# A change to a kernel

A Trainium2 kernel in Tile for eight cores. Each change is traced through the code before it is run; then its result is given, and at the end why.

## The kernel

This version passes the check below.

~~~python
import numpy as np
import concourse.bass as bass
import concourse.tile as tile
from concourse import mybir
from concourse.libnrt import ArmIdentity
from concourse.kernels.custom_comms.operand import get_peer_info
BF = mybir.dt.bfloat16
F32 = mybir.dt.float32
U16 = mybir.dt.uint16
ACT = mybir.ActivationFunctionType
ALU = mybir.AluOpType
POOL = mybir.EngineType.Pool
SP = mybir.EngineType.SP
NARM = 512
Q0 = [0, 9, 18, 27, 36, 45, 54]
QN = [9, 9, 9, 9, 9, 9, 10]
K0 = [0, 8, 17, 26, 35, 44, 53]
GROUPS = [[0, 1, 2, 3], [4, 5, 6]]
STYPE = [0, 1, 1, 1, 1, 1, 2]
SCALE = 32 ** -0.5
BIG = -30000.0
def input_shard_spec():
    return {"x": (("core_a", "core_b", "hbm"), None, None, None)}
def _rel(s, i):
    return min(max(i - 1, 0), 61) - K0[s]
def _mask_tables():
    left = np.zeros((128, 128), np.float32)
    for r in range(9):
        for a in range(11):
            for b in range(11):
                if not (r <= a <= r + 2):
                    left[r, a * 11 + b] = BIG
                if not (r <= b <= r + 2):
                    left[9 + r, a * 11 + b] = BIG
    offs = {}
    cols = []
    o = 0
    for ty, s in ((0, 0), (1, 1), (2, 6)):
        for gi, g in enumerate(GROUPS):
            offs[(ty, gi)] = o
            for blk in g:
                for i in range(Q0[s], Q0[s] + QN[s]):
                    for j in range(Q0[blk], Q0[blk] + QN[blk]):
                        v = np.zeros(32, np.float32)
                        v[_rel(s, i)] = 1.0
                        v[9 + _rel(blk, j)] = 1.0
                        cols.append(v)
                        o += 1
    right = np.stack(cols, axis=1)
    l4 = np.zeros((128, 128), np.float32)
    r4 = np.zeros((128, o), np.float32)
    for g in range(4):
        l4[32 * g:32 * g + 32] = left[:32]
        r4[32 * g:32 * g + 32] = right
    return l4, r4, offs, o
def kernel(tc, ins, outs):
    nc = tc.nc
    I = {k.replace("L0_conv_", ""): v for k, v in ins.items()}
    x2d = I["x"].rearrange("b h w c -> (b h w) c")
    out2d = outs[0].rearrange("b h w c -> (b h w) c")
    l4, r4, moffs, mtot = _mask_tables()
    l4_d = nc.inline_tensor(l4, name="mask_left")
    r4_d = nc.inline_tensor(r4, name="mask_right")
    eye_d = nc.inline_tensor(np.eye(128, dtype=np.float32), name="eye128")
    log2pa = {}
    for k in range(NARM):
        a = ArmIdentity(k, n=NARM)
        log2pa[(a.node_id_4, a.logical)] = a.pa
    from contextlib import ExitStack
    es = ExitStack()
    with es:
        sb = lambda name, bufs: es.enter_context(tc.sbuf_pool(name=name, bufs=bufs))
        es.enter_context(tc.manual_schedule(engines={mybir.EngineType.Activation, mybir.EngineType.PE}))
        cp = sb("const", 1)
        xp = sb("xp", 16)
        hp = sb("hp", 3)
        h2p = sb("h2p", 4)
        qkp = sb("qkp", 2)
        wp_ = sb("wp_", 2)
        vp = sb("vp", 2)
        pp = sb("pp", 2)
        rp = sb("rp", 2)
        tp = sb("tp", 2)
        up = sb("up", 3)
        gp = sb("gp", 4)
        op = sb("op", 2)
        sp = sb("sp", 2)
        psS = es.enter_context(tc.psum_pool(name="psS", bufs=1))
        psO = es.enter_context(tc.psum_pool(name="psO", bufs=1))
        psW = es.enter_context(tc.psum_pool(name="psW", bufs=2))
        S = psS.tile([128, 4, 512], F32, name="S", tag="S")
        xT = [[xp.tile([128, 2, 512], BF, name=f"xT{i}_{j}", tag="xT") for j in range(8)] for i in range(2)]
        def load(img):
            for j in range(8):
                nc.sync.dma_start_transpose(xT[img][j][:], x2d[img * 4096 + j * 512: img * 4096 + (j + 1) * 512, :])
        def const(shape, dt, name):
            return cp.tile(shape, dt, name=name)
        wqkv_raw = gp.tile([128, 2, 768], BF, name="wqkv_raw", tag="G")
        w1_raw = gp.tile([128, 2, 512], BF, name="w1_raw", tag="G")
        wqkv = const([128, 2, 768], BF, "wqkv")
        wp = const([128, 2, 256], BF, "wp")
        w1 = const([128, 2, 512], BF, "w1")
        w2 = const([128, 4, 256], BF, "w2")
        vecs = const([128, 18], BF, "vecs")
        vecf = const([128, 18], F32, "vecf")
        b1c = const([128, 4], BF, "b1c")
        b2b = const([128, 2, 256], BF, "b2b")
        ident = const([128, 128], BF, "ident")
        ml = const([128, 128], BF, "ml")
        mr = const([128, mtot], BF, "mr")
        ones = const([128, 32], BF, "ones")
        qkb = const([128, 2], F32, "qkb")
        pbe = const([128, 2], F32, "pbe")
        b1e = const([128, 4], F32, "b1e")
        vbb = const([128, 2], BF, "vbb")
        SET = "natural_log_exp_and_others"
        def load(img, js):
            for j in js:
                nc.sync.dma_start_transpose(xT[img][j][:], x2d[img * 4096 + j * 512: img * 4096 + (j + 1) * 512, :])
        load(0, range(2))
        nc.scalar.preload_act_table_set(SET)
        with nc.allow_non_contiguous_dma("small vectors"):
            vec = lambda nm, c, n: nc.gpsimd.dma_start(vecs[:, c:c + n], I[nm].rearrange("(m p) -> p m", p=128))
            nc.sync.dma_start(wqkv_raw[:], I["qkv_w"].rearrange("(k p) m -> p k m", p=128))
            vec("n1_w", 0, 2)
            vec("n1_b", 2, 2)
            vec("qkv_b", 8, 6)
            load(0, range(2, 4))
            nc.gpsimd.dma_start(ml[:], l4_d[:])
            nc.gpsimd.dma_start(mr[:], r4_d[:])
            load(0, range(4, 8))
            vec("n2_w", 4, 2)
            vec("n2_b", 6, 2)
            vec("proj_b", 14, 2)
            nc.gpsimd.dma_start(ident[:], eye_d[:])
            nc.sync.dma_start(wp[:], I["proj_w"].rearrange("(k p) m -> p k m", p=128))
            nc.sync.dma_start(w1_raw[:], I["mlp_w1"].rearrange("(k p) m -> p k m", p=128))
            nc.sync.dma_start(w2[:], I["mlp_w2"].rearrange("(k p) m -> p k m", p=128))
            nc.sync.dma_start(b1c[:], I["mlp_b1"].rearrange("(m p) -> p m", p=128))
            for t in range(2):
                nc.sync.dma_start(b2b[:, t, :], I["mlp_b2"][:].partition_broadcast(128))
        load(1, range(8))
        nc.vector.memset(ones[:], 1.0)
        def fold0():
            nc.vector.tensor_copy(vecf[:, 0:4], vecs[:, 0:4])
            nc.vector.tensor_copy(vecf[:, 8:14], vecs[:, 8:14])
            for k in range(2):
                nc.vector.tensor_scalar(wqkv[:, k, :], wqkv_raw[:, k, :], vecf[:, k:k + 1], None, op0=ALU.mult)
        def fold_bias(dst, w, m, src, add):
            pb = psW.tile([128, 512], F32, name="pw", tag="w")
            for k in range(2):
                nc.tensor.matmul(pb[:, 0:1], w[:, k, m * 128:(m + 1) * 128], src[k], start=(k == 0), stop=(k == 1))
            nc.vector.tensor_tensor(dst, pb[:, 0:1], add, op=ALU.add)
        def fold1():
            n1b = [vecs[:, 2 + k:3 + k] for k in range(2)]
            for m in range(2):
                fold_bias(qkb[:, m:m + 1], wqkv_raw, m, n1b, vecf[:, 8 + m:9 + m])
            for m in range(2):
                fold_bias(vbb[:, m:m + 1], wqkv_raw, 4 + m, n1b, vecf[:, 12 + m:13 + m])
        def fold2():
            nc.vector.tensor_copy(vecf[:, 4:8], vecs[:, 4:8])
            nc.vector.tensor_copy(vecf[:, 14:16], vecs[:, 14:16])
            for k in range(2):
                nc.vector.tensor_scalar(w1[:, k, :], w1_raw[:, k, :], vecf[:, 4 + k:5 + k], None, op0=ALU.mult)
            for m in range(2):
                fold_bias(pbe[:, m:m + 1], wp, m, [vbb[:, k:k + 1] for k in range(2)], vecf[:, 14 + m:15 + m])
            for m in range(4):
                fold_bias(b1e[:, m:m + 1], w1_raw, m, [vecs[:, 6 + k:7 + k] for k in range(2)], b1c[:, m:m + 1])
        class Asinh:
            def __init__(self, dst, src, before=None, eng=None):
                self.dst, self.src, self.before = dst, src, before
                self.eng = eng or nc.gpsimd
            def prep(self):
                if self.before:
                    self.before()
                self.u = up.tile([128, 2, 512], F32, name="u", tag="u")
                self.eng.tensor_tensor(self.u[:], self.src[:], self.src[:], op=ALU.mult)
            def p1(self):
                u, x = self.u, self.src
                nc.scalar.activation(u[:], u[:], ACT.Ln, bias=1.0)
                nc.scalar.activation(u[:], u[:], ACT.Exp, scale=0.5)
                sg = tp.tile([128, 2, 512], BF, name="sg", tag="sg")
                nc.vector.tensor_scalar(sg[:].bitcast(U16), x[:].bitcast(U16), 0x7FFF, None, op0=ALU.bitwise_and)
                nc.vector.tensor_tensor(u[:], sg[:], u[:], op=ALU.add)
            def p2(self):
                u, x = self.u, self.src
                sg = tp.tile([128, 2, 512], BF, name="sg", tag="sg")
                d = self.dst
                L = tp.tile([128, 2, 512], BF, name="L", tag="L")
                nc.scalar.activation(L[:], u[:], ACT.Ln)
                nc.vector.tensor_scalar(sg[:].bitcast(U16), x[:].bitcast(U16), 0x8000, 0x3F80, op0=ALU.bitwise_and, op1=ALU.bitwise_or)
                v = lambda t: t[:].rearrange("p k (r c) -> p k r c", c=64)
                self.eng.tensor_tensor(d, v(L), v(sg), op=ALU.mult)
        big = lambda nm: hp.tile([128, 64, 2, 64], BF, name=nm, tag="h")
        h1 = [None, None]
        A = [None, None]
        H2 = {}
        G = {}
        def a1(img, j, eng=None):
            return Asinh(h1[img][:, 8 * j:8 * j + 8].rearrange("p r k c -> p k r c"), xT[img][j], eng=eng)
        def proj(img, j):
            for m in range(2):
                ps = psW.tile([128, 512], F32, name="pw", tag="w")
                for hh in range(2):
                    nc.tensor.matmul(ps[:].rearrange("p (r c) -> p r c", c=64), wp[:, hh, m * 128:(m + 1) * 128],
                                     A[img][:, 8 * j:8 * j + 8, hh, :], start=(hh == 0), stop=(hh == 1))
                xt = xT[img][j]
                nc.vector.scalar_tensor_tensor(xt[:, m, :], ps[:], pbe[:, m:m + 1], xt[:, m, :], op0=ALU.add, op1=ALU.add)
        def a2(img, j):
            H2[img, j] = h = h2p.tile([128, 2, 512], BF, name=f"h2_{img}_{j}", tag="h2")
            return Asinh(h[:].rearrange("p k (r c) -> p k r c", c=64), xT[img][j], before=lambda: proj(img, j))
        def qkv(img, s):
            hv = h1[img]
            Kt = qkp.tile([128, 2, 7, 121], BF, name="Kt", tag="K")
            Qt = qkp.tile([128, 2, 640], BF, name="Qt", tag="Q")
            Vt = vp.tile([128, 7, 256], BF, name="Vt", tag="V")
            Wt = wp_.tile([128, 2, 7, 121], BF, name="Wt", tag="W")
            work = []
            def window(b):
                nc.gpsimd.tensor_copy(Wt[:, :, b, :].rearrange("p k (r c) -> p k r c", c=11),
                                      hv[:, K0[s]:K0[s] + 11, :, K0[b]:K0[b] + 11].rearrange("p r k c -> p k r c"))
            def kproj(hh, b0, nb):
                ps = psW.tile([128, 512], F32, name="pw", tag="w")
                for k in range(2):
                    nc.tensor.matmul(ps[:, :nb * 121], wqkv[:, k, (2 + hh) * 128:(3 + hh) * 128],
                                     Wt[:, k, b0:b0 + nb, :].rearrange("p b t -> p (b t)"), start=(k == 0), stop=(k == 1))
                nc.vector.tensor_copy(Kt[:, hh, b0:b0 + nb, :].rearrange("p b t -> p (b t)"), ps[:, :nb * 121])
            def qproj(hh, r0, nr):
                ps = psW.tile([128, 512], F32, name="pw", tag="w")
                for k in range(2):
                    nc.tensor.matmul(ps[:, :nr * 64].rearrange("p (r c) -> p r c", c=64), wqkv[:, k, hh * 128:(hh + 1) * 128],
                                     hv[:, Q0[s] + r0:Q0[s] + r0 + nr, k, :], start=(k == 0), stop=(k == 1))
                nc.vector.tensor_scalar(Qt[:, hh, r0 * 64:(r0 + nr) * 64], ps[:, :nr * 64], qkb[:, hh:hh + 1], None, op0=ALU.add)
            def vproj(b0, nb):
                ps = psW.tile([128, 512], F32, name="pw", tag="w")
                for b in range(nb):
                    for k in range(2):
                        nc.tensor.matmul(ps[:121, b * 256:(b + 1) * 256], Wt[:, k, b0 + b, :], wqkv[:, k, 512:768], start=(k == 0), stop=(k == 1))
                nc.vector.tensor_copy(Vt[:121, b0:b0 + nb, :], ps[:121, :nb * 256].rearrange("p (b c) -> p b c", b=nb))
            def w4():
                for b in range(7):
                    window(b)
            n2 = QN[s] - 5
            work = [w4,
                    lambda: (qproj(0, 0, 5), qproj(0, 5, n2)),
                    lambda: (qproj(1, 0, 5), qproj(1, 5, n2)),
                    lambda: (kproj(0, 0, 4), kproj(0, 4, 3)),
                    lambda: (vproj(0, 2), vproj(2, 2)),
                    lambda: (vproj(4, 2), vproj(6, 1)),
                    lambda: (kproj(1, 0, 4), kproj(1, 4, 3))]
            return (Qt, Kt, Vt), work
        class HG:
            def __init__(self, img, s, gi, hh, QKV):
                self.img, self.s, self.gi, self.hh = img, s, gi, hh
                self.Qt, self.Kt, self.Vt = QKV
                self.grp = GROUPS[gi]
                self.nr = QN[s]
                self.offs = {}
                o = 0
                for b in self.grp:
                    self.offs[b] = o
                    o += self.nr * QN[b]
                self.n = o
            def scores(self):
                n, nr, hh, offs = self.n, self.nr, self.hh, self.offs
                mo = moffs[(STYPE[self.s], self.gi)]
                Qv = self.Qt[:].rearrange("p h (r c) -> p h r c", c=64)
                for g in range(4):
                    nc.tensor.matmul(S[:121, g, :n], ml[32 * g:32 * g + 18, :121], mr[32 * g:32 * g + 18, mo:mo + n],
                                     start=True, stop=False, tile_position=(32 * g, 0))
                for b in self.grp:
                    w = QN[b]
                    for g in range(4):
                        nc.tensor.matmul(S[:121, g, offs[b]:offs[b] + nr * w],
                                         self.Kt[32 * g:32 * g + 32, hh, b, :],
                                         Qv[32 * g:32 * g + 32, hh, 0:nr, Q0[b]:Q0[b] + w],
                                         start=False, stop=(b == self.grp[-1]), tile_position=(32 * g, 0))
            def exp(self):
                n = self.n
                self.P = P = pp.tile([128, 4, 360], BF, name="P", tag="P")
                nc.scalar.activation(P[:121, :, :n], S[:121, :, :n], ACT.Exp, scale=SCALE)
            def pv(self):
                n, nr, hh, offs, P = self.n, self.nr, self.hh, self.offs, self.P
                self.O = O = psO.tile([128, 512], F32, name="O", tag="O")
                self.D = D = psO.tile([128, 512], F32, name="D", tag="D")
                for g in range(4):
                    nc.tensor.matmul(D[32 * g:32 * g + 32, :n], ones[:121, :32], P[:121, g, :n],
                                     start=True, stop=True, tile_position=(0, 32 * g))
                for b in self.grp:
                    w = QN[b]
                    for g in range(4):
                        nc.tensor.matmul(O[32 * g:32 * g + 32, offs[b]:offs[b] + nr * w],
                                         self.Vt[:121, b, hh * 128 + 32 * g:hh * 128 + 32 * g + 32],
                                         P[:121, g, offs[b]:offs[b] + nr * w],
                                         start=True, stop=True, tile_position=(0, 32 * g))
            def norm(self):
                n, nr, hh, s, O = self.n, self.nr, self.hh, self.s, self.O
                r = rp.tile([128, 360], F32, name="r", tag="r")
                nc.scalar.activation(r[:, :n], self.D[:, :n], ACT.Ln)
                nc.scalar.activation(r[:, :n], r[:, :n], ACT.Exp, scale=-1.0)
                rows = A[self.img][:, Q0[s]:Q0[s] + nr, hh]
                runs = [(0, 4)] if self.gi == 0 else [(4, 2), (6, 1)]
                for b0, nb in runs:
                    w, lo = QN[b0], self.offs[b0]
                    hi = lo + nb * nr * w
                    src = lambda t: t[:, lo:hi].rearrange("p (b r c) -> p b r c", b=nb, c=w)
                    nc.vector.tensor_tensor(rows[:, :, Q0[b0]:Q0[b0] + nb * w].rearrange("p r (b c) -> p b r c", c=w),
                                            src(O), src(r), op=ALU.mult)
        def mlp1(img, j):
            g = gp.tile([128, 4, 512], BF, name="G", tag="G")
            h2 = H2[img, j]
            for m in range(4):
                if m == 1:
                    ps = psO.tile([128, 512], F32, name="O", tag="O")
                elif m == 3:
                    ps = psO.tile([128, 512], F32, name="D", tag="D")
                else:
                    ps = psW.tile([128, 512], F32, name="pw", tag="w")
                for k in range(2):
                    nc.tensor.matmul(ps[:], w1[:, k, m * 128:(m + 1) * 128], h2[:, k, :], start=(k == 0), stop=(k == 1))
                nc.scalar.activation(g[:, m, :], ps[:], ACT.Gelu, bias=b1e[:, m:m + 1])
            G[img, j] = g
        def gelu_batch(img, js):
            nc.scalar.preload_act_table_set("gelu_and_others")
            for j in js:
                mlp1(img, j)
            if max(js) < 7 or img == 0:
                nc.scalar.preload_act_table_set(SET)
        def mlp2(img, j, i):
            g, xt = G[img, j], xT[img][j]
            ps = psW.tile([128, 512], F32, name="pw", tag="w")
            for t in range(2):
                for k in range(4):
                    nc.tensor.matmul(ps[:, t * 256:(t + 1) * 256], g[:, k, i * 256 + t:i * 256 + 256:2], w2[:, k, :], start=(k == 0), stop=False)
                for c in range(2):
                    nc.tensor.matmul(ps[:, t * 256 + c * 128:t * 256 + (c + 1) * 128],
                                     xt[:, c, i * 256 + t:i * 256 + 256:2], ident[:], start=False, stop=(c == 1))
            ot = op.tile([128, 512], BF, name="ot", tag="ot")
            nc.vector.tensor_tensor(ot[:], ps[:], b2b[:].rearrange("p t c -> p (t c)"), op=ALU.add)
            send(img, j * 512 + i * 256, ot)
        def send(img, tok, ot):
            st = sp.tile([128, 7, 512], BF, name="st", tag="st")
            dst = lambda q: out2d[(q * 2 + img) * 4096 + tok:(q * 2 + img) * 4096 + tok + 256, :].rearrange("(p t) c -> p (t c)", t=2)
            with tc.collective(replica_groups=[list(range(8))], shared_outs=[st[:]], sems=1, alternate_barrier_sems=True) as cc:
                sem = cc.sems[0]
                for arm in tc.SwitchCoreId([POOL, SP], n=NARM):
                    r = arm.logical % 8
                    base = arm.logical - r
                    root = log2pa[(arm.node_id_4, base)]
                    if r != 0:
                        pi = get_peer_info(arm.pa, root)
                        cc.remote_dma(st[:, r - 1, :], ot[:], remote_sem=sem, pid=pi.peer_pid,
                                      routing_id=pi.peer_routing_id, dma_engine_mask=pi.peer_dma_mask)
                    else:
                        tot = sum(bin(get_peer_info(log2pa[(arm.node_id_4, base + q)], arm.pa).peer_dma_mask).count("1") for q in range(1, 8))
                        cc.wait_entry_barrier(synchronizes=[st[:]])
                        cc.wait_inc(sem, tot, acquire=[st[:]])
                        nc.sync.dma_start(dst(0), ot[:])
                        for q in range(1, 8):
                            nc.sync.dma_start(dst(q), st[:, q - 1, :])
        class Fill:
            def __init__(self):
                self.todo, self.pend, self.prepped, self.g = [], None, 0, -1
            def add(self, g, make):
                self.todo.append((g, make))
            def prep_next(self):
                if self.prepped == 0 and self.todo and self.todo[0][0] <= self.g:
                    self.todo[0] = (self.todo[0][0], self.todo[0][1]())
                    self.todo[0][1].prep()
                    self.prepped = 1
            def step(self):
                self.prep_next()
                unit = self.todo.pop(0)[1]
                self.prepped = 0
                unit.p1()
                self.prep_next()
                old, self.pend = self.pend, unit
                return old.p2 if old else lambda: None
            def flush(self):
                if self.pend:
                    self.pend.p2()
                self.pend = None
            def run(self, n):
                for _ in range(n):
                    self.step()()
        fill = Fill()
        h1[0] = big("h1_0")
        for j in range(3):
            fill.add(-1, lambda j=j: a1(0, j, nc.vector))
        fill.run(1)
        fold0()
        fold1()
        fill.run(1)
        fill.flush()
        nxt, work = qkv(0, 0)
        for w in work:
            w()
        fill.run(1)
        fill.flush()
        A[0] = big("A0")
        h1[1] = big("h1_1")
        count = {g: 0 for g in range(16)}
        def unit(g, early, f, img, j):
            fill.add(early, lambda: f(img, j))
            count[g] += 1
        for g in range(14):
            if g < 6:
                unit(g, g - 1, a1, (g + 3) // 8, (g + 3) % 8)
            if 5 <= g < 12:
                unit(g, g - 1, a1, 1, g - 4)
            if 1 <= g < 7:
                unit(g, g, a2, 0, g - 1)
            if g == 7:
                unit(g, g, a2, 0, 6)
                unit(g, g, a2, 0, 7)
            if g >= 8:
                unit(g, g, a2, 1, g - 8)
        unit(14, 14, a2, 1, 6)
        unit(15, 14, a2, 1, 7)
        gelu_after = {4: (0, range(0, 4)), 8: (0, range(4, 8)), 11: (1, range(0, 4))}
        prev = None
        cur = [HG(0, 0, gi, hh, nxt) for hh in range(2) for gi in range(2)]
        cur[0].scores()
        pcs = []
        for g in range(14):
            img, s = divmod(g, 7)
            if g == 1:
                fold2()
            if g == 7:
                A[1] = big("A1")
            if g + 1 < 14:
                nxt, work = qkv(*divmod(g + 1, 7))
                work[0]()
                wq = work[1:]
                after = [HG(*divmod(g + 1, 7), gi, hh, nxt) for hh in range(2) for gi in range(2)]
            else:
                wq, after = [], []
            slots = [[], [], [], []]
            n = count[g]
            for i in range(n):
                slots[4 * i // n].append(0)
                slots[(4 * i + 2) // n if n < 3 else (4 * i + 2) // n].append(1)
            quota = -(-len(pcs) // (min([b for b in gelu_after if b >= g], default=13) - g + 1))
            first = 0 if quota > 3 else 1
            p2 = None
            for i in range(4):
                hg = cur[i]
                hg.exp()
                if i < 3:
                    cur[i + 1].scores()
                elif after and g not in gelu_after:
                    after[0].scores()
                if prev:
                    prev.norm()
                if i == 0:
                    fill.g = g
                    fill.prep_next()
                if wq:
                    wq.pop(0)()
                hg.pv()
                prev = hg
                if wq and i < 2:
                    wq.pop(0)()
                for kind in slots[i]:
                    if kind == 0:
                        p2 = fill.step()
                    else:
                        p2()
                if i >= first and pcs and quota > 0:
                    mlp2(*pcs.pop(0))
                    quota -= 1
            if g == 0:
                fill.flush()
            cur = after
            if g in gelu_after:
                prev.norm()
                prev = None
                fill.flush()
                im, js = gelu_after[g]
                gelu_batch(im, js)
                pcs += [(im, j, i) for j in js for i in range(2)]
                after[0].scores()
        prev.norm()
        fill.g = 14
        while pcs:
            mlp2(*pcs.pop(0))
        fill.run(1)
        gelu_batch(1, range(4, 6))
        fill.run(1)
        fill.flush()
        for j in (4, 5):
            for i in range(2):
                mlp2(1, j, i)
        gelu_batch(1, range(6, 8))
        for j in (6, 7):
            for i in range(2):
                mlp2(1, j, i)
~~~

## The check

Each version is built for the chip and then run in the instruction-level simulator with its race detector on. The run must end, and the outputs must be finite and agree with the reference within bounds. A version can fail by a data race, a semaphore race, a deadlock, NaN or inf, wrong values, a read of memory that it has not written, or a refusal by the build. The simulator fills memory that was never written with NaN and refuses most reads of bytes that still belong to an earlier tile. Tile gives a tile its slot at its first write; tiles of one tag take their slots in the order in which the code first writes them, while other ready work may be reordered; a deadlock over slots is found when the kernel is built. The race detector takes semaphore waits and drains, with what follows from them, as order. Queue order serves between TensorE's matmuls and transposes, except in the row-tile case below; on another engine it does not order a compute instruction's write after an earlier compute instruction's read, whatever the distance. It also counts as data races, when nothing orders them, two engines on one PSUM bank and 32-partition quadrant, reads included; two matmuls from different row tiles of one tiling mode into one bank and quadrant; and two Pool instructions in which different Q7 cores both read or both write the same 16 partitions, the cores being counted from each operand's start partition. A wait on an engine's compute instruction covers its earlier compute instructions. Most reads of SBUF or PSUM bytes last written under another tensor's name are refused, padding included.

## Change 1, to the kernel above

~~~diff
--- before.py
+++ after.py
@@ -15,7 +15,6 @@
 Q0 = [0, 9, 18, 27, 36, 45, 54]
 QN = [9, 9, 9, 9, 9, 9, 10]
 K0 = [0, 8, 17, 26, 35, 44, 53]
-GROUPS = [[0, 1, 2, 3], [4, 5, 6]]
 STYPE = [0, 1, 1, 1, 1, 1, 2]
 SCALE = 32 ** -0.5
 BIG = -30000.0
@@ -36,16 +35,15 @@
     cols = []
     o = 0
     for ty, s in ((0, 0), (1, 1), (2, 6)):
-        for gi, g in enumerate(GROUPS):
-            offs[(ty, gi)] = o
-            for blk in g:
-                for i in range(Q0[s], Q0[s] + QN[s]):
-                    for j in range(Q0[blk], Q0[blk] + QN[blk]):
-                        v = np.zeros(32, np.float32)
-                        v[_rel(s, i)] = 1.0
-                        v[9 + _rel(blk, j)] = 1.0
-                        cols.append(v)
-                        o += 1
+        for blk in range(7):
+            offs[(ty, blk)] = o
+            for i in range(Q0[s], Q0[s] + QN[s]):
+                for j in range(Q0[blk], Q0[blk] + QN[blk]):
+                    v = np.zeros(32, np.float32)
+                    v[_rel(s, i)] = 1.0
+                    v[9 + _rel(blk, j)] = 1.0
+                    cols.append(v)
+                    o += 1
     right = np.stack(cols, axis=1)
     l4 = np.zeros((128, 128), np.float32)
     r4 = np.zeros((128, o), np.float32)
@@ -70,7 +68,7 @@
     es = ExitStack()
     with es:
         sb = lambda name, bufs: es.enter_context(tc.sbuf_pool(name=name, bufs=bufs))
-        es.enter_context(tc.manual_schedule(engines={mybir.EngineType.Activation, mybir.EngineType.PE}))
+        es.enter_context(tc.manual_schedule(engines={mybir.EngineType.Activation, mybir.EngineType.PE, mybir.EngineType.DVE}))
         cp = sb("const", 1)
         xp = sb("xp", 16)
         hp = sb("hp", 3)
@@ -78,17 +76,16 @@
         qkp = sb("qkp", 2)
         wp_ = sb("wp_", 2)
         vp = sb("vp", 2)
-        pp = sb("pp", 2)
+        pp = sb("pp", 3)
         rp = sb("rp", 2)
         tp = sb("tp", 2)
         up = sb("up", 3)
         gp = sb("gp", 4)
         op = sb("op", 2)
         sp = sb("sp", 2)
-        psS = es.enter_context(tc.psum_pool(name="psS", bufs=1))
-        psO = es.enter_context(tc.psum_pool(name="psO", bufs=1))
+        psS = es.enter_context(tc.psum_pool(name="psS", bufs=2))
+        psO = es.enter_context(tc.psum_pool(name="psO", bufs=2))
         psW = es.enter_context(tc.psum_pool(name="psW", bufs=2))
-        S = psS.tile([128, 4, 512], F32, name="S", tag="S")
         xT = [[xp.tile([128, 2, 512], BF, name=f"xT{i}_{j}", tag="xT") for j in range(8)] for i in range(2)]
         def load(img):
             for j in range(8):
@@ -120,18 +117,18 @@
         load(0, range(2))
         nc.scalar.preload_act_table_set(SET)
         with nc.allow_non_contiguous_dma("small vectors"):
-            vec = lambda nm, c, n: nc.gpsimd.dma_start(vecs[:, c:c + n], I[nm].rearrange("(m p) -> p m", p=128))
-            nc.sync.dma_start(wqkv_raw[:], I["qkv_w"].rearrange("(k p) m -> p k m", p=128))
-            vec("n1_w", 0, 2)
-            vec("n1_b", 2, 2)
-            vec("qkv_b", 8, 6)
+            vec = lambda nm, c, n, q: q.dma_start(vecs[:, c:c + n], I[nm].rearrange("(m p) -> p m", p=128))
+            nc.scalar.dma_start(wqkv_raw[:], I["qkv_w"].rearrange("(k p) m -> p k m", p=128))
+            vec("n1_w", 0, 2, nc.scalar)
+            vec("n1_b", 2, 2, nc.scalar)
+            vec("qkv_b", 8, 6, nc.scalar)
             load(0, range(2, 4))
             nc.gpsimd.dma_start(ml[:], l4_d[:])
             nc.gpsimd.dma_start(mr[:], r4_d[:])
             load(0, range(4, 8))
-            vec("n2_w", 4, 2)
-            vec("n2_b", 6, 2)
-            vec("proj_b", 14, 2)
+            vec("n2_w", 4, 2, nc.gpsimd)
+            vec("n2_b", 6, 2, nc.gpsimd)
+            vec("proj_b", 14, 2, nc.gpsimd)
             nc.gpsimd.dma_start(ident[:], eye_d[:])
             nc.sync.dma_start(wp[:], I["proj_w"].rearrange("(k p) m -> p k m", p=128))
             nc.sync.dma_start(w1_raw[:], I["mlp_w1"].rearrange("(k p) m -> p k m", p=128))
@@ -181,7 +178,7 @@
                 nc.scalar.activation(u[:], u[:], ACT.Exp, scale=0.5)
                 sg = tp.tile([128, 2, 512], BF, name="sg", tag="sg")
                 nc.vector.tensor_scalar(sg[:].bitcast(U16), x[:].bitcast(U16), 0x7FFF, None, op0=ALU.bitwise_and)
-                nc.vector.tensor_tensor(u[:], sg[:], u[:], op=ALU.add)
+                self.eng.tensor_tensor(u[:], sg[:], u[:], op=ALU.add)
             def p2(self):
                 u, x = self.u, self.src
                 sg = tp.tile([128, 2, 512], BF, name="sg", tag="sg")
@@ -190,7 +187,7 @@
                 nc.scalar.activation(L[:], u[:], ACT.Ln)
                 nc.vector.tensor_scalar(sg[:].bitcast(U16), x[:].bitcast(U16), 0x8000, 0x3F80, op0=ALU.bitwise_and, op1=ALU.bitwise_or)
                 v = lambda t: t[:].rearrange("p k (r c) -> p k r c", c=64)
-                self.eng.tensor_tensor(d, v(L), v(sg), op=ALU.mult)
+                nc.vector.tensor_tensor(d, v(L), v(sg), op=ALU.mult)
         big = lambda nm: hp.tile([128, 64, 2, 64], BF, name=nm, tag="h")
         h1 = [None, None]
         A = [None, None]
@@ -250,70 +247,79 @@
                     lambda: (kproj(1, 0, 4), kproj(1, 4, 3))]
             return (Qt, Kt, Vt), work
         class HG:
-            def __init__(self, img, s, gi, hh, QKV):
-                self.img, self.s, self.gi, self.hh = img, s, gi, hh
+            def __init__(self, img, s, blocks, hhs, QKV):
+                self.img, self.s, self.blocks, self.hhs = img, s, blocks, hhs
                 self.Qt, self.Kt, self.Vt = QKV
-                self.grp = GROUPS[gi]
                 self.nr = QN[s]
-                self.offs = {}
-                o = 0
-                for b in self.grp:
+                self.offs, o = {}, 0
+                for b in blocks:
                     self.offs[b] = o
                     o += self.nr * QN[b]
                 self.n = o
+                self.m = o * 2 * len(hhs)
+            def at(self, t, hh, g, lo, n):
+                if len(self.hhs) == 2:
+                    return t[:121, hh, g * self.n + lo:g * self.n + lo + n]
+                return t[:121, g // 2, (g % 2) * self.n + lo:(g % 2) * self.n + lo + n]
             def scores(self):
-                n, nr, hh, offs = self.n, self.nr, self.hh, self.offs
-                mo = moffs[(STYPE[self.s], self.gi)]
+                n, nr, offs = self.n, self.nr, self.offs
+                mo = moffs[(STYPE[self.s], self.blocks[0])]
                 Qv = self.Qt[:].rearrange("p h (r c) -> p h r c", c=64)
-                for g in range(4):
-                    nc.tensor.matmul(S[:121, g, :n], ml[32 * g:32 * g + 18, :121], mr[32 * g:32 * g + 18, mo:mo + n],
-                                     start=True, stop=False, tile_position=(32 * g, 0))
-                for b in self.grp:
-                    w = QN[b]
+                self.S = S = psS.tile([128, 2, 512], F32, name="S", tag="S")
+                for hh in self.hhs:
                     for g in range(4):
-                        nc.tensor.matmul(S[:121, g, offs[b]:offs[b] + nr * w],
-                                         self.Kt[32 * g:32 * g + 32, hh, b, :],
-                                         Qv[32 * g:32 * g + 32, hh, 0:nr, Q0[b]:Q0[b] + w],
-                                         start=False, stop=(b == self.grp[-1]), tile_position=(32 * g, 0))
+                        nc.tensor.matmul(self.at(S, hh, g, 0, n), ml[32 * g:32 * g + 18, :121], mr[32 * g:32 * g + 18, mo:mo + n],
+                                         start=True, stop=False, tile_position=(32 * g, 0))
+                    for b in self.blocks:
+                        w = QN[b]
+                        for g in range(4):
+                            nc.tensor.matmul(self.at(S, hh, g, offs[b], nr * w),
+                                             self.Kt[32 * g:32 * g + 32, hh, b, :],
+                                             Qv[32 * g:32 * g + 32, hh, 0:nr, Q0[b]:Q0[b] + w],
+                                             start=False, stop=(b == self.blocks[-1]), tile_position=(32 * g, 0))
             def exp(self):
-                n = self.n
-                self.P = P = pp.tile([128, 4, 360], BF, name="P", tag="P")
-                nc.scalar.activation(P[:121, :, :n], S[:121, :, :n], ACT.Exp, scale=SCALE)
+                self.P = P = pp.tile([128, 2, 486], BF, name="P", tag="P")
+                nc.scalar.activation(P[:121, :, :self.m], self.S[:121, :, :self.m], ACT.Exp, scale=SCALE)
             def pv(self):
-                n, nr, hh, offs, P = self.n, self.nr, self.hh, self.offs, self.P
+                n, nr, offs, P = self.n, self.nr, self.offs, self.P
                 self.O = O = psO.tile([128, 512], F32, name="O", tag="O")
-                self.D = D = psO.tile([128, 512], F32, name="D", tag="D")
-                for g in range(4):
-                    nc.tensor.matmul(D[32 * g:32 * g + 32, :n], ones[:121, :32], P[:121, g, :n],
-                                     start=True, stop=True, tile_position=(0, 32 * g))
-                for b in self.grp:
-                    w = QN[b]
+                for e, hh in enumerate(self.hhs):
                     for g in range(4):
-                        nc.tensor.matmul(O[32 * g:32 * g + 32, offs[b]:offs[b] + nr * w],
-                                         self.Vt[:121, b, hh * 128 + 32 * g:hh * 128 + 32 * g + 32],
-                                         P[:121, g, offs[b]:offs[b] + nr * w],
+                        nc.tensor.matmul(O[32 * g:32 * g + 32, 256 + e * n:256 + e * n + n], ones[:121, :32], self.at(P, hh, g, 0, n),
                                          start=True, stop=True, tile_position=(0, 32 * g))
+                for e, hh in enumerate(self.hhs):
+                    for b in self.blocks:
+                        w = QN[b]
+                        for g in range(4):
+                            nc.tensor.matmul(O[32 * g:32 * g + 32, e * n + offs[b]:e * n + offs[b] + nr * w],
+                                             self.Vt[:121, b, hh * 128 + 32 * g:hh * 128 + 32 * g + 32],
+                                             self.at(P, hh, g, offs[b], nr * w),
+                                             start=True, stop=True, tile_position=(0, 32 * g))
             def norm(self):
-                n, nr, hh, s, O = self.n, self.nr, self.hh, self.s, self.O
-                r = rp.tile([128, 360], F32, name="r", tag="r")
-                nc.scalar.activation(r[:, :n], self.D[:, :n], ACT.Ln)
+                n, nr, s, O = self.n * len(self.hhs), self.nr, self.s, self.O
+                r = rp.tile([128, 256], F32, name="r", tag="r")
+                nc.scalar.activation(r[:, :n], O[:, 256:256 + n], ACT.Ln)
                 nc.scalar.activation(r[:, :n], r[:, :n], ACT.Exp, scale=-1.0)
-                rows = A[self.img][:, Q0[s]:Q0[s] + nr, hh]
-                runs = [(0, 4)] if self.gi == 0 else [(4, 2), (6, 1)]
-                for b0, nb in runs:
-                    w, lo = QN[b0], self.offs[b0]
-                    hi = lo + nb * nr * w
-                    src = lambda t: t[:, lo:hi].rearrange("p (b r c) -> p b r c", b=nb, c=w)
-                    nc.vector.tensor_tensor(rows[:, :, Q0[b0]:Q0[b0] + nb * w].rearrange("p r (b c) -> p b r c", c=w),
-                                            src(O), src(r), op=ALU.mult)
+                rows = A[self.img][:, Q0[s]:Q0[s] + nr]
+                b0, w = self.blocks[0], QN[self.blocks[0]]
+                if len(self.hhs) == 2:
+                    dst = rows[:, :, :, Q0[b0]:Q0[b0] + w].rearrange("p r h c -> p h r c")
+                    src = lambda t: t[:, :n].rearrange("p (h r c) -> p h r c", h=2, c=w)
+                else:
+                    nb = len(self.blocks)
+                    dst = rows[:, :, self.hhs[0], Q0[b0]:Q0[b0] + nb * w].rearrange("p r (b c) -> p b r c", c=w)
+                    src = lambda t: t[:, :n].rearrange("p (b r c) -> p b r c", b=nb, c=w)
+                nc.vector.tensor_tensor(dst, src(O), src(r), op=ALU.mult)
+        def head_groups(img, s, QKV):
+            step = 3 if QN[s] == 9 else 2
+            out = [HG(img, s, list(range(b, b + step)), [hh], QKV) for hh in range(2) for b in range(0, 6, step)]
+            return out + [HG(img, s, [6], [0, 1], QKV)]
         def mlp1(img, j):
             g = gp.tile([128, 4, 512], BF, name="G", tag="G")
             h2 = H2[img, j]
             for m in range(4):
-                if m == 1:
+                if m % 2 == 1:
                     ps = psO.tile([128, 512], F32, name="O", tag="O")
-                elif m == 3:
-                    ps = psO.tile([128, 512], F32, name="D", tag="D")
                 else:
                     ps = psW.tile([128, 512], F32, name="pw", tag="w")
                 for k in range(2):
@@ -389,9 +395,9 @@
             fill.add(-1, lambda j=j: a1(0, j, nc.vector))
         fill.run(1)
         fold0()
-        fold1()
         fill.run(1)
         fill.flush()
+        fold1()
         nxt, work = qkv(0, 0)
         for w in work:
             w()
@@ -418,69 +424,73 @@
         unit(14, 14, a2, 1, 6)
         unit(15, 14, a2, 1, 7)
         gelu_after = {4: (0, range(0, 4)), 8: (0, range(4, 8)), 11: (1, range(0, 4))}
-        prev = None
-        cur = [HG(0, 0, gi, hh, nxt) for hh in range(2) for gi in range(2)]
+        pcs = []
+        cur = head_groups(0, 0, nxt)
         cur[0].scores()
-        pcs = []
+        hist = []
         for g in range(14):
             img, s = divmod(g, 7)
             if g == 1:
                 fold2()
             if g == 7:
                 A[1] = big("A1")
+            after, wq = [], []
             if g + 1 < 14:
                 nxt, work = qkv(*divmod(g + 1, 7))
                 work[0]()
                 wq = work[1:]
-                after = [HG(*divmod(g + 1, 7), gi, hh, nxt) for hh in range(2) for gi in range(2)]
-            else:
-                wq, after = [], []
-            slots = [[], [], [], []]
+                after = head_groups(*divmod(g + 1, 7), nxt)
+            N = len(cur)
             n = count[g]
-            for i in range(n):
-                slots[4 * i // n].append(0)
-                slots[(4 * i + 2) // n if n < 3 else (4 * i + 2) // n].append(1)
+            slots = [[] for _ in range(N)]
+            for i in range(2 * n):
+                slots[1 + i * (N - 1) // (2 * n)].append(i % 2)
+            wslots = [[] for _ in range(N)]
+            for i, w in enumerate(wq):
+                wslots[i * (N - 1) // len(wq)].append(w)
             quota = -(-len(pcs) // (min([b for b in gelu_after if b >= g], default=13) - g + 1))
-            first = 0 if quota > 3 else 1
             p2 = None
-            for i in range(4):
+            for i in range(N):
                 hg = cur[i]
+                if i + 1 < N:
+                    cur[i + 1].scores()
+                elif after:
+                    after[0].scores()
                 hg.exp()
-                if i < 3:
-                    cur[i + 1].scores()
-                elif after and g not in gelu_after:
-                    after[0].scores()
-                if prev:
-                    prev.norm()
-                if i == 0:
+                hist.append(hg)
+                if len(hist) >= 3:
+                    hist[-3].norm()
+                    hist.pop(0)
+                if i == 1:
                     fill.g = g
                     fill.prep_next()
-                if wq:
-                    wq.pop(0)()
-                hg.pv()
-                prev = hg
-                if wq and i < 2:
-                    wq.pop(0)()
+                for w in wslots[i][:1]:
+                    w()
+                if len(hist) >= 2:
+                    hist[-2].pv()
+                for w in wslots[i][1:]:
+                    w()
                 for kind in slots[i]:
                     if kind == 0:
                         p2 = fill.step()
                     else:
                         p2()
-                if i >= first and pcs and quota > 0:
+                if pcs and quota > 0 and (i > 0 or quota >= N):
                     mlp2(*pcs.pop(0))
                     quota -= 1
             if g == 0:
                 fill.flush()
             cur = after
+            if g in gelu_after or g == 13:
+                hist[-1].pv()
+                for h in hist:
+                    h.norm()
+                hist = []
             if g in gelu_after:
-                prev.norm()
-                prev = None
                 fill.flush()
                 im, js = gelu_after[g]
                 gelu_batch(im, js)
                 pcs += [(im, j, i) for j in js for i in range(2)]
-                after[0].scores()
-        prev.norm()
         fill.g = 14
         while pcs:
             mlp2(*pcs.pop(0))
~~~

### Trace

1. Hunks in order.
- `GROUPS` is removed. `_mask_tables` keys offsets by `(ty, blk)`, with columns still appended in block order.
- DVE joins `manual_schedule`.
- `pp` goes from 2 to 3 bufs, and `psS` and `psO` from 1 to 2. The global `S` is dropped.
- `wqkv_raw` and three `vec` loads move to `nc.scalar`.
- In `Asinh.p1` the add moves to `self.eng`; in `p2` the multiply moves to `nc.vector`.
- `HG` is rewritten: S is `[128, 2, 512]`, P is `[128, 2, 486]`, D is folded into O at column 256, and r is `[128, 256]`.
- `head_groups` is new. `mlp1` takes tag O for odd m. `fold1` moves after a flush.
- The main loop is pipelined through `hist`, with norm two groups late and pv one group late.

2. PSUM space. S is 2 x 512 x 4 B = 4 KiB, so 2 banks, times 2 bufs = 4 banks. O is 1 bank times 2 = 2. `pw` is 1 times 2 = 2. The total is 8 of 8 banks, which fits exactly.

3. Do the shapes fit?
- For s<6, step 3: n = 3·81 = 243, m = 486, which is P's last dimension. With block 6 and both heads: n = 90, m = 360.
- For s=6, step 2: n = 180, m = 360. With block 6: n = 100, m = 400.
- In O the sums start at 256. Numerators reach 243, 180 or 200, and sums end at most at 499. r holds 256.
- All are inside one bank or tile.

4. Mask columns. `mo = moffs[(STYPE[self.s], self.blocks[0])]` with `mo:mo + n`. Blocks of one group are consecutive and each adds nr·QN[b] columns, so the slice matches `offs`. `mtot` is unchanged because every type still lists all seven blocks.

5. Moved loads. `vecs[:, 0:4]` and `[:, 8:14]` now arrive from the ACT queue, and `fold0` reads exactly those after Tile's semaphores. The old `nc.sync` load of `wqkv_raw` could not cast, since casting is tied to the GpSimd queue, and ACT is also a hardware queue; the legality is the same. `fold1` comes later but still before `qkv(0, 0)`, the first reader of `qkb`. `vbb` is read in `fold2` at g = 1.

6. Does DVE in program order create a slot cycle?
- S: `cur[i + 1].scores()` precedes `hg.exp()`. At that point S(i) is live and S(i-1) was read by exp one trip earlier. Two slots suffice.
- P: exp(i) writes P(i) while P(i-1) awaits its pv. Three slots suffice.
- O: at trip i, `hist[-3].norm()` releases O(i-2) before `hist[-2].pv()` takes a slot for O(i-1). Two slots suffice.
- At gelu points, `hist[-1].pv()` and every norm come before `gelu_batch` writes O tiles. There `after[0].scores()` has already been issued before the last exp, holding one S slot, and the next group's second scores takes the slot freed by that exp.
- For S, P and O every release precedes the next acquire in code order, so no cycle shows there.

7. Asinh. The add on Pool reads `sg` and `u`, both in SBUF and starting at partition 0, so each core keeps its own 16 partitions. No PSUM operand reaches Pool. Both operations are plain tensor_tensor forms.

8. Now the score writes. Question: which banks do the four row tiles hit? `at` returns `t[:121, g // 2, (g % 2) * self.n + lo: ...]` for one head. With n = 243:
- g = 0: bank 0, columns 0-242.
- g = 1: bank 0, columns 243-485.
- g = 2 and g = 3: bank 1, at the same two ranges.

The outputs cover partitions 0-120, so quadrants 0-3. Each matmul carries `tile_position=(32 * g, 0)`, so g = 0 and g = 1 are different row tiles of the same 32-row mode. They now write one bank and the same quadrants. Previously `S[:121, g, :n]` gave each g its own bank.

9. Does anything order g = 0 against g = 1? The instructions are adjacent on the TensorE queue. The Trainium skill's page "PSUM — Partial Sum Buffer" says different row tiles must not access one PSUM bank at the same time and that software has to keep them apart; measured, such writes into one bank and quadrant raise the collision error or give silently wrong sums. Tile gives two TensorE instructions only queue order, which does not serve across row tiles. No explicit wait or dependency sits between the loop trips over g. The two matmuls are issued back to back and nothing separates them. This happens on the first `cur[0].scores()` and in every later group. In the two-head case (block 6) all four row tiles share bank `hh`.

10. Accumulation bits in the same place. The mask matmul of g = 0 has `start=True`. The one of g = 1 also has `start=True` in bank 0, and on trn2 the first matmul of a group clears the bits of the whole 2 KiB bank in the quadrants written. So g = 0's columns have clear bits when its Kt·Qt matmul with `start=False` follows, and that matmul overwrites the mask instead of adding to it. For g = 0 and g = 2 the -30000 entries vanish, and keys outside the neighbourhood enter the softmax. On trn2, by this fault alone, the numbers are finite but wrong.

11. Does the same happen in O? There the positions are `(0, 32 * g)`: column tiles, each in its own quadrant g, all with K = 121 and one row tile. The sum and numerator matmuls each have `start=True, stop=True` and none accumulates, so cleared bits cost nothing. No fault in O.

12. Uninitialised reads: exp reads `S[:121, :, :m]`. The four g ranges fill 0..m in both banks, so every byte is written. `P[:121]` is read only where written. Norm reads O at 0..n and 256..256+n on all 128 partitions, covered by the four column tiles. Nothing unwritten is met.

13. Weighing. Two faults follow from packing two or four row tiles in one S bank. One is the unordered writes by different row tiles to one bank and quadrant, present from the first score group. The other is the lost masks. The race is met first, during the run, and is certain on every schedule, since nothing orders the pairs. The build has no visible ground for refusal. The forecast is a data race in PSUM on the score matmuls.

Verdict before the run: it fails with a data race (chance of passing: 3 in 100).

### Result

The version failed with a data race.

~~~text
concourse.bass_interp.WorkerRaceCondition: Worker process crashed during simulation: 1 (exit code 1), 2 (exit code 1), 3 (exit code 1), 4 (exit code 1), 5 (exit code 1), 6 (exit code 1), 7 (exit code 1), 8 (exit code 1)
Worker 1 raised bass_rust.PsumBankConflict: PSUM bank conflict (core 0): PE WRITE(S_339) and the earlier PE WRITE(S_339) both use PSUM bank 0, partitions 0-31, and nothing orders them: the earlier instruction is PE instruction #78 and engine PE is only synchronized with PE instructions through #68. PSUM collision: two Tensor Engine matmuls from different row tiles (stationary operands at SBUF partitions 0 and 32, tiling mode 32x128) write the same PSUM bank quadrant (partitions 0-120 and 0-120) without ordering. The PE array runs different row tiles of one tiling mode concurrently; on trn2 thi [cut]
Prior Instruction I-340 :  PE Matmult wait:S[DMASW1_88]>=16 out=[dt.float32@S_339_set:[[1024, 121], [1, 243]]] in=[dt.bfloat16@mr_175_set:[[1792, 18], [1, 243]], dt.bfloat16@ml_174_set:[[128, 18], [1, 121]]] start_tensor_calc=True stop_tensor_calc=False tile_size=(32, 128) tile_position=(0, 0) ldweights=False  layer=timed_kernel
Current Instruction I-341 :  PE Matmult out=[dt.float32@S_339_set+243:[[1024, 121], [1, 243]]] in=[dt.bfloat16@mr_175_set+57344:[[1792, 18], [1, 243]], dt.bfloat16@ml_174_set+4096:[[128, 18], [1, 121]]] start_tensor_calc=True stop_tensor_calc=False tile_size=(32, 128) tile_position=(32, 0) ldweights=False  layer=timed_kernel
Prior Instruction Traceback:
File "kernel.py", line 429, in kernel
cur[0].scores()
File "kernel.py", line 271, in scores
nc.tensor.matmul(self.at(S, hh, g, 0, n), ml[32 * g:32 * g + 18, :121], mr[32 * g:32 * g + 18, mo:mo + n],
~~~

## Trying a fix

Steps 8 and 9 found it: PE instruction #78 and the earlier I-340 are the g = 1 and g = 0 mask matmuls, stationary partitions 32 and 0, both in bank 0 of S_339 (offset 243). Each row tile needs its own bank, which also cures step 10's cleared bits.

~~~diff
--- before.py
+++ after.py
@@ -259,26 +259,31 @@
                 self.m = o * 2 * len(hhs)
             def at(self, t, hh, g, lo, n):
-                if len(self.hhs) == 2:
-                    return t[:121, hh, g * self.n + lo:g * self.n + lo + n]
-                return t[:121, g // 2, (g % 2) * self.n + lo:(g % 2) * self.n + lo + n]
+                o = (g % 2) * (self.m // 2) + self.hhs.index(hh) * self.n + lo
+                return t[:121, g // 2, o:o + n]
             def scores(self):
                 n, nr, offs = self.n, self.nr, self.offs
                 mo = moffs[(STYPE[self.s], self.blocks[0])]
                 Qv = self.Qt[:].rearrange("p h (r c) -> p h r c", c=64)
-                self.S = S = psS.tile([128, 2, 512], F32, name="S", tag="S")
-                for hh in self.hhs:
-                    for g in range(4):
-                        nc.tensor.matmul(self.at(S, hh, g, 0, n), ml[32 * g:32 * g + 18, :121], mr[32 * g:32 * g + 18, mo:mo + n],
-                                         start=True, stop=False, tile_position=(32 * g, 0))
-                    for b in self.blocks:
-                        w = QN[b]
-                        for g in range(4):
-                            nc.tensor.matmul(self.at(S, hh, g, offs[b], nr * w),
-                                             self.Kt[32 * g:32 * g + 32, hh, b, :],
-                                             Qv[32 * g:32 * g + 32, hh, 0:nr, Q0[b]:Q0[b] + w],
-                                             start=False, stop=(b == self.blocks[-1]), tile_position=(32 * g, 0))
+                self.S = []
+                for pair in range(2):
+                    S = psS.tile([128, 2, 512], F32, name="S", tag="S")
+                    self.S.append(S)
+                    for e, hh in enumerate(self.hhs):
+                        for g in (2 * pair, 2 * pair + 1):
+                            nc.tensor.matmul(S[:121, g % 2, e * n:e * n + n], ml[32 * g:32 * g + 18, :121], mr[32 * g:32 * g + 18, mo:mo + n],
+                                             start=True, stop=False, tile_position=(32 * g, 0))
+                        for b in self.blocks:
+                            w = QN[b]
+                            lo = e * n + offs[b]
+                            for g in (2 * pair, 2 * pair + 1):
+                                nc.tensor.matmul(S[:121, g % 2, lo:lo + nr * w],
+                                                 self.Kt[32 * g:32 * g + 32, hh, b, :],
+                                                 Qv[32 * g:32 * g + 32, hh, 0:nr, Q0[b]:Q0[b] + w],
+                                                 start=False, stop=(b == self.blocks[-1]), tile_position=(32 * g, 0))
             def exp(self):
                 self.P = P = pp.tile([128, 2, 486], BF, name="P", tag="P")
-                nc.scalar.activation(P[:121, :, :self.m], self.S[:121, :, :self.m], ACT.Exp, scale=SCALE)
+                for pair in range(2):
+                    nc.scalar.activation(P[:121, pair, :self.m].rearrange("p (g c) -> p g c", g=2),
+                                         self.S[pair][:121, :, :self.m // 2], ACT.Exp, scale=SCALE)
             def pv(self):
                 n, nr, offs, P = self.n, self.nr, self.offs, self.P
@@ -453,9 +458,9 @@
             for i in range(N):
                 hg = cur[i]
+                hg.exp()
                 if i + 1 < N:
                     cur[i + 1].scores()
                 elif after:
                     after[0].scores()
-                hg.exp()
                 hist.append(hg)
                 if len(hist) >= 3:
~~~

Each group fills two S tiles, so its four row tiles have four banks; a reused slot waits for the exp that read it. PSUM stays at 8 banks, and a bank holds at most 243 columns. P keeps 486 columns, and `pv` reads the layout that `exp` writes. With both slots taken by one group, `exp` must precede the next `scores` in time; the patch gives the code the same order. A second head restarts a bank only after the first head's sums are complete. The remaining risk is a hidden fault further on. Chance of passing: 82 in 100.

The patched version passed the check.

The pass, not run on a chip, confirms that one row tile per bank cures the fault. It gives up whole-group double buffering: the next group's first scores now wait for the first half of `exp`. The sentence above the patch mislabels the message: "the earlier instruction is PE instruction #78" is I-340, the g = 0 matmul; g = 1 is I-341. The forecast's "`exp` must precede the next `scores`" was not tested alone, so the need for that swap is not proven.

## Why change 1 failed

The deciding rule, given by the message and by the Trainium skill's PSUM page, is that queue order does not separate different row tiles of one tiling mode in one bank and quadrant. The original kernel was protected by `S[:121, g, :n]`, which gave each g its own bank.

A chip would be harmed: the page measured error 1004 at four or more fp32 columns per matmul, and these write 243 (this kernel on a chip: not run).

The trace in hindsight. The forecast was right, and steps 8 and 9 decided it. Step 5's argument covers only `wqkv_raw`, which the original already loaded on `nc.sync`. The three `vec` loads came from the GpSimd queue, where a cast is allowed, so their legality on the ACT queue rested on input dtypes that are not printed. Those loads stay in the patched version, which settles them for the check. Step 10's second fault follows from the skill page but was never reached: not run. Its "For g = 0 and g = 2" holds for the one-head groups only: in the block 6 groups all four g share a bank, so g = 0, 1 and 2 would lose their masks. The patched version does not have it: each g has its own bank, and one head's accumulation ends before the next head's `start=True`. Step 6's conclusion is borne out by the build: a deadlock over slots is found there, and the failing version was built and began to run.

To carry over. When a change packs matmuls with different row `tile_position` values into fewer PSUM banks, compute the bank and quadrants of each: different row tiles of one tiling mode that share both need separate banks or quadrants, or an explicit order, and each `start=True` clears accumulation bits across its whole bank in the quadrants it writes.
